# A change to a kernel

A Trainium2 kernel in Tile for eight cores. Each change is traced through the code before it is run; then its result is given, and at the end why.

## The inputs

From the reference program:

~~~python
kernel_name = 'mk_prb_d1_jaxref_r8_9a3f7e'
_drawn_inputs = setup_float32
def setup_float32(seed: int=0):
    np.random.seed(seed)
    _w = jnp.asarray
    def _L0_attn_setup():
        import jax, jax.numpy as jnp
        import numpy as np
        B, S, E, H = (4, 256, 128, 16)
        D = E // H
        def _split_heads(x):
            b, s, _ = x.shape
            return x.reshape(b, s, H, D).transpose(0, 2, 1, 3)
        key = jax.random.key(0)
        ks = jax.random.split(key, 6)
        scale = 1.0 / np.sqrt(E)
        return {'inputs': jax.random.normal(ks[0], (B, S, E), dtype=jnp.float32), 'Wq': jax.random.normal(ks[1], (E, E), dtype=jnp.float32) * scale, 'bq': jnp.zeros((E,), dtype=jnp.float32), 'Wk': jax.random.normal(ks[2], (E, E), dtype=jnp.float32) * scale, 'bk': jnp.zeros((E,), dtype=jnp.float32), 'Wv': jax.random.normal(ks[3], (E, E), dtype=jnp.float32) * scale, 'bv': jnp.zeros((E,), dtype=jnp.float32), 'Wo': jax.random.normal(ks[4], (E, E), dtype=jnp.float32) * scale, 'bo': jnp.zeros((E,), dtype=jnp.float32)}
    _L0_attn_in = _L0_attn_setup()
    def _L0_ffn_setup():
        import jax, jax.numpy as jnp
        import numpy as np
        TOP_K = 2
        key = jax.random.key(0)
        k0, k1, k2, k3, k4 = jax.random.split(key, 5)
        B, S, D, H, E = (4, 256, 128, 256, 8)
        x = jax.random.normal(k0, (B, S, D), dtype=jnp.float32)
        router_w = jax.random.normal(k1, (E, D), dtype=jnp.float32) * D ** (-0.5)
        w_gate = jax.random.normal(k2, (E, D, H), dtype=jnp.float32) * D ** (-0.5)
        w_up = jax.random.normal(k3, (E, D, H), dtype=jnp.float32) * D ** (-0.5)
        w_down = jax.random.normal(k4, (E, H, D), dtype=jnp.float32) * H ** (-0.5)
        return {'x': x, 'router_w': router_w, 'w_gate': w_gate, 'w_up': w_up, 'w_down': w_down}
    _L0_ffn_in = _L0_ffn_setup()
    _d = {'L0_attn_inputs': _L0_attn_in['inputs'], 'L0_attn_Wq': _L0_attn_in['Wq'], 'L0_attn_bq': _L0_attn_in['bq'], 'L0_attn_Wk': _L0_attn_in['Wk'], 'L0_attn_bk': _L0_attn_in['bk'], 'L0_attn_Wv': _L0_attn_in['Wv'], 'L0_attn_bv': _L0_attn_in['bv'], 'L0_attn_Wo': _L0_attn_in['Wo'], 'L0_attn_bo': _L0_attn_in['bo'], 'L0_ffn_router_w': _L0_ffn_in['router_w'], 'L0_ffn_w_gate': _L0_ffn_in['w_gate'], 'L0_ffn_w_up': _L0_ffn_in['w_up'], 'L0_ffn_w_down': _L0_ffn_in['w_down']}
    _x0 = _d['L0_attn_inputs']
    _d['L0_attn_inputs'] = jax.random.normal(jax.random.fold_in(jax.random.key(0), 1), (4, 1024, 128), dtype=_x0.dtype)
    del _x0
    return _d
def setup_float32(seed=0):
    import zlib
    import numpy as np
    out = dict(_drawn_inputs(seed))
    spreads = {'L0_attn_bq': (0.0, 0.8),
     'L0_attn_bk': (0.0, 0.8),
     'L0_attn_bv': (0.0, 0.1),
     'L0_attn_bo': (0.0, 0.1)}
    factors = {}
    for name, (base, spread) in spreads.items():
        noise = np.random.default_rng([zlib.crc32(name.encode()), seed]).standard_normal(out[name].shape)
        drawn = base * np.exp(spread * noise) if base else spread * noise
        out[name] = jnp.asarray(drawn.astype(out[name].dtype))
    for name, factor in factors.items():
        out[name] = (out[name] * factor).astype(out[name].dtype)
    return out
def setup_inputs():
    return {k: jnp.asarray(v).astype(jnp.bfloat16) for k, v in setup_float32(0).items()}
~~~

## The kernel

This version passes the check below.

~~~python
import concourse.bass as bass
from concourse import mybir
from concourse.libnrt import (
    PhysicalAddress,
    get_dma_mask_from_physical,
    logical_to_physical_core_id,
)
F32 = mybir.dt.float32
BF16 = mybir.dt.bfloat16
I32 = mybir.dt.int32
ALU = mybir.AluOpType
ACT = mybir.ActivationFunctionType
AX = mybir.AxisListType
SAFE_SCORE = 70.0
def input_shard_spec():
    return {"L0_attn_inputs": (("core_a", "core_b"), None, None)}
def _constants(nc, cp):
    ident = cp.tile([128, 128], BF16, name="ident")
    nc.gpsimd.memset(ident[:], 1.0)
    nc.gpsimd.affine_select(
        out=ident[:], in_=ident[:], compare_op=ALU.is_equal, fill=0.0,
        base=0, pattern=[[-1, 128]], channel_multiplier=1,
    )
    scr = cp.tile([128, 2], F32, name="scr")
    nc.gpsimd.memset(scr[:], 1e-5)
    vext = cp.tile([128, 8, 16, 9], BF16, name="vext")
    nc.gpsimd.memset(vext[:], 1.0)
    recv = cp.tile([128, 8, 512], BF16, name="recv")
    nc.gpsimd.memset(recv[:], 0.0)
    return ident, scr, vext, recv
def kernel(tc, ins, outs):
    nc = tc.nc
    out = outs[0]
    x_in = ins["L0_attn_inputs"]
    Wq, Wk, Wv, Wo = (ins["L0_attn_" + n] for n in ("Wq", "Wk", "Wv", "Wo"))
    bq, bk, bv, bo = (ins["L0_attn_" + n] for n in ("bq", "bk", "bv", "bo"))
    rw, wg, wu, wd = (ins["L0_ffn_" + n] for n in ("router_w", "w_gate", "w_up", "w_down"))
    PE, DVE, POOL, SP, ACTE = (
        mybir.EngineType.PE,
        mybir.EngineType.DVE,
        mybir.EngineType.Pool,
        mybir.EngineType.SP,
        mybir.EngineType.Activation,
    )
    INV = 1.0 / (8.0**0.5)
    with (
        tc.sbuf_pool(name="const", bufs=1) as cp,
        tc.sbuf_pool(name="pp", bufs=6) as ppool,
        tc.sbuf_pool(name="hp", bufs=3) as hpool,
        tc.psum_pool(name="ps", bufs=3) as ps,
        tc.psum_pool(name="pw", bufs=1) as pw,
        tc.psum_pool(name="po", bufs=1) as po,
        tc.manual_schedule(),
        tc.collective(
            replica_groups=[list(range(8))], shared_outs=[(consts := _constants(nc, cp))[3][:]], sems=3
        ) as cc,
    ):
        ident, scr, vext, recv = consts
        x_sb = cp.tile([128, 2, 4, 128], BF16, name="x_sb")
        nc.sync.dma_start(out=x_sb[:], in_=x_in[0].rearrange("(h p j) d -> p h j d", h=2, p=128, j=4))
        wqk = cp.tile([128, 2, 128], BF16, name="wqk")
        wg_sb = cp.tile([128, 8, 256], BF16, name="wg_sb")
        nc.sync.dma_start(out=wg_sb[:, 0:2], in_=wg[0:2].rearrange("e d h -> d e h"))
        nc.sync.dma_start(out=wqk[:, 1], in_=Wk[:, :])
        nc.sync.dma_start(out=wqk[:, 0], in_=Wq[:, :])
        bqk = cp.tile([128, 2], BF16, name="bqk")
        nc.scalar.dma_start(out=bqk[:, 0:1], in_=bq[:].unsqueeze(1))
        nc.scalar.dma_start(out=bqk[:, 1:2], in_=bk[:].unsqueeze(1))
        nc.sync.dma_start(out=wg_sb[:, 2:8], in_=wg[2:8].rearrange("e d h -> d e h"))
        wvo = cp.tile([128, 2, 128], BF16, name="wvo")
        nc.sync.dma_start(out=wvo[:, 0], in_=Wv[:, :])
        bvo_bc = cp.tile([128, 2, 128], BF16, name="bvo_bc")
        nc.sync.dma_start(out=bvo_bc[:, 0], in_=bv[:].unsqueeze(0).to_broadcast([128, 128]))
        rw_sb = cp.tile([8, 128], BF16, name="rw_sb")
        nc.sync.dma_start(out=rw_sb[:], in_=rw[:, :])
        wu_sb = cp.tile([128, 8, 256], BF16, name="wu_sb")
        nc.sync.dma_start(out=wu_sb[:], in_=wu[:].rearrange("e d h -> d e h"))
        nc.sync.dma_start(out=bvo_bc[:, 1], in_=bo[:].unsqueeze(0).to_broadcast([128, 128]))
        wd_sb = cp.tile([128, 8, 2, 128], BF16, name="wd_sb")
        nc.sync.dma_start(out=wd_sb[:], in_=wd[:].rearrange("e (c p) d -> p e c d", p=128))
        nc.sync.dma_start(out=wvo[:, 1], in_=Wo[:, :])
        ones = cp.tile([128, 512], BF16, name="ones")
        nc.vector.memset(ones[:], 1.0)
        half = nc.partition_id(engines=[DVE]) % 2
        bcol = cp.tile([128, 2], F32, name="bcol")
        nc.gpsimd.tensor_copy(out=bcol[:], in_=bqk[:])
        nc.scalar.activation(scr[:, 0:1], scr[:, 1:2], ACT.Sqrt)
        idv = ident[:].rearrange("p (g s d) -> p s g d", g=4, s=4)
        km = cp.tile([128, 4], F32, name="km")
        nc.vector.tensor_reduce(out=km[:], in_=idv, axis=AX.XY, op=ALU.add)
        kone = cp.tile([128, 5], F32, name="kone")
        nc.vector.tensor_reduce(out=kone[:, 0:4], in_=idv[:, :, :, 0], axis=AX.X, op=ALU.add)
        nc.vector.tensor_copy(out=kone[:, 4:5], in_=kone[:, 0:1])
        qm = cp.tile([128, 4], F32, name="qm")
        nc.vector.tensor_scalar(
            out=qm[:], in0=kone[:, 1:5], scalar1=-1.0, scalar2=1.0, op0=ALU.mult, op1=ALU.add
        )
        blk = cp.tile([128, 16], F32, name="blk")
        nc.vector.tensor_reduce(
            out=blk[:], in_=ident[:].rearrange("p (h d) -> p h d", d=8), axis=AX.X, op=ALU.add
        )
        warm = ps.tile([128, 2, 512], F32, name="warm", tag="s")
        for i in range(16):
            nc.tensor.matmul(warm[:, i % 2], lhsT=ones[:, 0:128], rhs=ones[:], start=True, stop=True)
        xs = cp.tile([128, 2, 4, 128], BF16, name="xs")
        stats = cp.tile([128, 8, 6], F32, name="stats")
        mv = cp.tile([128, 8, 2], F32, name="mv")
        rstd = cp.tile([128, 8], F32, name="rstd")
        xn = cp.tile([128, 2, 4, 128], BF16, name="xn")
        xnT = cp.tile([128, 2, 512], BF16, name="xnT")
        std = cp.tile([128, 8], F32, name="std")
        def ln_stats(h):
            nc.vector.tensor_copy(out=xs[:, h], in_=x_sb[:, bass.ds(1 - half if h else half, 1)].squeeze(1))
            for j in range(4):
                nc.vector.bn_stats(out=stats[:, 4 * h + j], in_=xs[:, h, j])
            for j in range(4):
                nc.vector.bn_aggr(out=mv[:, 4 * h + j], in_=stats[:, 4 * h + j])
            nc.scalar.activation(
                std[:, 4 * h : 4 * h + 4], mv[:, 4 * h : 4 * h + 4, 1], ACT.Sqrt, bias=scr[:, 1:2]
            )
        def ln_apply(h):
            nc.vector.reciprocal(rstd[:, 4 * h : 4 * h + 4], std[:, 4 * h : 4 * h + 4])
            for j in range(4):
                i = 4 * h + j
                nc.vector.tensor_scalar(
                    out=xn[:, h, j], in0=xs[:, h, j], scalar1=mv[:, i, 0:1], scalar2=rstd[:, i : i + 1],
                    op0=ALU.subtract, op1=ALU.mult,
                )
        ln_stats(0)
        ln_stats(1)
        nc.scalar.activation(scr[:, 0:1], scr[:, 1:2], ACT.Silu)
        ln_apply(0)
        xnTm = xnT[:, 0]
        qc = cp.tile([128, 512], BF16, name="qc")
        kc = cp.tile([128, 2, 512], BF16, name="kc")
        qT = cp.tile([128, 4, 512], BF16, name="qT")
        kT = cp.tile([128, 4, 2, 512], BF16, name="kT")
        sg = cp.tile([128, 16, 512], BF16, name="sg")
        def xtrans(h, pool, tag):
            tp = pool.tile([128, 4, 128], BF16, name="tp", tag=tag)
            for j in range(4):
                nc.tensor.transpose(tp[:, j], xn[:, h, j], ident[:])
            return tp
        def kproj(h, pool, tag):
            w = pool.tile([128, 512], F32, name="w", tag=tag)
            nc.tensor.matmul(w[:], lhsT=wqk[:, 1], rhs=xnT[:, h], start=True, stop=True)
            return w
        def gate_silu(c0):
            gp = ps.tile([128, 2, 512], F32, name="gp", tag="s")
            for c in (c0, c0 + 1):
                nc.tensor.matmul(
                    gp[:, c - c0], lhsT=wg_sb[:, c // 2, (c % 2) * 128 : (c % 2 + 1) * 128], rhs=xnTm,
                    start=True, stop=True,
                )
            nc.scalar.activation(sg[:, c0 : c0 + 2], gp[:], ACT.Silu)
        def kset(eng, s, h):
            eng.tensor_scalar(
                out=kT[:, s, h], in0=kc[:, h], scalar1=km[:, s : s + 1], scalar2=kone[:, s + 1 : s + 2],
                op0=ALU.mult, op1=ALU.add,
            )
        def qset(eng, s):
            eng.tensor_scalar(
                out=qT[:, s], in0=qc[:], scalar1=qm[:, s : s + 1], scalar2=0.0, op0=ALU.mult, op1=ALU.add
            )
        xmT = cp.tile([128, 4, 128], BF16, name="xmT")
        rwT = cp.tile([128, 8], BF16, name="rwT")
        def xtr():
            tr = pw.tile([128, 5, 128], BF16, name="tr", tag="w")
            for j in range(4):
                nc.tensor.transpose(tr[:, j], xs[:, 0, j], ident[:])
            nc.tensor.transpose(tr[:, 4, 0:8], rw_sb[:], ident[0:8, 0:8])
            nc.vector.tensor_copy(out=xmT[:], in_=tr[:, 0:4])
            nc.vector.tensor_copy(out=rwT[:], in_=tr[:, 4, 0:8])
        lgc = cp.tile([128, 5, 8], F32, name="lgc")
        lg = cp.tile([128, 4, 8], F32, name="lg")
        mw = cp.tile([128, 4, 8], F32, name="mw")
        mx8 = cp.tile([128, 4, 8], F32, name="mx8")
        rep = cp.tile([128, 4, 8], F32, name="rep")
        sel = cp.tile([128, 4, 8], F32, name="sel")
        th = cp.tile([128, 4, 8], F32, name="th")
        gs = cp.tile([128, 4], F32, name="gs")
        gate = cp.tile([128, 4, 8], BF16, name="gate")
        def logits():
            w = po.tile([128, 5, 8], F32, name="w", tag="o")
            for j in range(4):
                nc.tensor.matmul(w[:, j], lhsT=xmT[:, j], rhs=rwT[:], start=True, stop=True)
            nc.tensor.matmul(w[:, 4], lhsT=ones[:, 0:128], rhs=rwT[:], start=True, stop=True)
            nc.vector.tensor_copy(out=lgc[:], in_=w[:])
            nc.vector.tensor_tensor(
                out=mw[:], in0=mv[:, 0:4, 0].unsqueeze(2).to_broadcast([128, 4, 8]),
                in1=lgc[:, 4].unsqueeze(1).to_broadcast([128, 4, 8]), op=ALU.mult,
            )
            nc.vector.tensor_tensor(out=lg[:], in0=lgc[:, 0:4], in1=mw[:], op=ALU.subtract)
            nc.vector.tensor_tensor(
                out=lg[:], in0=lg[:], in1=rstd[:, 0:4].unsqueeze(2).to_broadcast([128, 4, 8]), op=ALU.mult
            )
        def gates():
            nc.vector.tensor_scalar(out=th[:], in0=th[:], scalar1=1.0, scalar2=0.5, op0=ALU.add, op1=ALU.mult)
            nc.vector.tensor_tensor(out=th[:], in0=th[:], in1=sel[:], op=ALU.mult)
            nc.vector.reduce_sum(out=gs[:], in_=th[:], axis=AX.X)
            nc.vector.tensor_scalar_add(gs[:], gs[:], 1e-10)
            nc.vector.reciprocal(gs[:], gs[:])
            nc.vector.tensor_tensor(
                out=gate[:], in0=th[:], in1=gs[:].unsqueeze(2).to_broadcast([128, 4, 8]), op=ALU.mult
            )
        tp = xtrans(0, pw, "w")
        nc.vector.tensor_copy(out=xnT[:, 0], in_=tp[:].rearrange("p j t -> p (j t)"))
        ln_apply(1)
        gate_silu(0)
        ko = kproj(0, po, "o")
        gate_silu(2)
        cq = pw.tile([128, 512], F32, name="cq", tag="w")
        nc.tensor.matmul(cq[:], lhsT=wqk[:, 0], rhs=xnTm, start=True, stop=True)
        gate_silu(4)
        nc.vector.tensor_scalar(out=kc[:, 0], in0=ko[:], scalar1=bcol[:, 1:2], scalar2=None, op0=ALU.add)
        nc.vector.tensor_scalar(out=qc[:], in0=cq[:], scalar1=bcol[:, 0:1], scalar2=None, op0=ALU.add)
        tp = xtrans(1, po, "o")
        nc.vector.tensor_copy(out=xnT[:, 1], in_=tp[:].rearrange("p j t -> p (j t)"))
        gate_silu(6)
        xtr()
        ko = kproj(1, pw, "w")
        gate_silu(8)
        logits()
        gate_silu(10)
        nc.scalar.activation(th[:], lg[:], ACT.Tanh, scale=0.5)
        nc.vector.tensor_scalar(out=kc[:, 1], in0=ko[:], scalar1=bcol[:, 1:2], scalar2=None, op0=ALU.add)
        for c0 in (12, 14):
            gate_silu(c0)
        nc.scalar.activation(scr[:, 0:1], scr[:, 1:2], ACT.Exp)
        am = cp.tile([128, 2], F32, name="am")
        for j in range(4):
            nc.vector.max(out=mx8[:, j], in_=lg[:, j])
        nc.vector.tensor_reduce(out=am[:, 0:1], in_=qc[:], axis=AX.X, op=ALU.max, apply_absolute_value=True)
        nc.vector.memset(mx8[:, :, 2:8], 3.0e38)
        nc.vector.tensor_reduce(
            out=am[:, 1:2], in_=kc[:].rearrange("p a b -> p (a b)"), axis=AX.X, op=ALU.max,
            apply_absolute_value=True,
        )
        for j in range(2):
            nc.vector.match_replace(out=rep[:, j], in_to_replace=mx8[:, j], in_values=lg[:, j], imm_value=-3.0e38)
        pr = cp.tile([128, 1], F32, name="pr")
        nc.vector.tensor_tensor(out=pr[:], in0=am[:, 0:1], in1=am[:, 1:2], op=ALU.mult)
        for j in range(2, 4):
            nc.vector.match_replace(out=rep[:, j], in_to_replace=mx8[:, j], in_values=lg[:, j], imm_value=-3.0e38)
        bd_ps = po.tile([1, 16], F32, name="bd_ps", tag="o")
        nc.tensor.matmul(bd_ps[:], lhsT=pr[:], rhs=blk[:], start=True, stop=True)
        bmax = cp.tile([1, 1], F32, name="bmax")
        nc.vector.reduce_max(out=bmax[:], in_=bd_ps[:], axis=AX.X)
        nc.vector.tensor_tensor(out=sel[:], in0=rep[:], in1=lg[:], op=ALU.not_equal)
        okf = cp.tile([1, 1], I32, name="okf")
        nc.vector.tensor_scalar(out=okf[:], in0=bmax[:], scalar1=SAFE_SCORE / INV, scalar2=None, op0=ALU.is_le)
        kset(nc.gpsimd, 0, 0)
        qset(nc.gpsimd, 0)
        kset(nc.gpsimd, 0, 1)
        for s in (1, 2, 3):
            for h in range(2):
                kset(nc.gpsimd, s, h)
            qset(nc.gpsimd, s)
        def vproj(h):
            w = (po if h else pw).tile([128, 512], F32, name="w", tag="o" if h else "w")
            for j in range(4):
                nc.tensor.matmul(
                    w[:, j * 128 : (j + 1) * 128], lhsT=xnT[:, h, j * 128 : (j + 1) * 128], rhs=wvo[:, 0],
                    start=True, stop=True,
                )
            nc.vector.tensor_tensor(
                out=vext[:, 4 * h : 4 * h + 4, :, 0:8],
                in0=w[:].rearrange("p (b h d) -> p b h d", h=16, d=8),
                in1=bvo_bc[:, 0].rearrange("p (h d) -> p h d", d=8).unsqueeze(1).to_broadcast([128, 4, 16, 8]),
                op=ALU.add,
            )
        gT = cp.tile([8, 512], BF16, name="gT")
        gD = nc.dram_tensor("gD", [8, 512], BF16)
        gB = cp.tile([128, 8, 512], BF16, name="gB")
        xge = cp.tile([128, 8, 512], BF16, name="xge")
        xbo = cp.tile([128, 4, 128], F32, name="xbo")
        def gate_bc():
            w = pw.tile([8, 512], F32, name="w", tag="w")
            for j in range(4):
                nc.tensor.matmul(
                    w[:, j * 128 : (j + 1) * 128], lhsT=gate[:, j], rhs=ident[:], start=True, stop=True
                )
            nc.vector.tensor_copy(out=gT[:], in_=w[:])
            nc.sync.dma_start(out=gD[:], in_=gT[:])
            for e in range(0, 8, 4):
                nc.sync.dma_start(
                    out=gB[:, e : e + 4], in_=gD[e : e + 4].unsqueeze(0).to_broadcast([128, 4, 512])
                )
            nc.gpsimd.tensor_tensor(
                out=xbo[:], in0=xs[:, 0], in1=bvo_bc[:, 1].unsqueeze(1).to_broadcast([128, 4, 128]), op=ALU.add
            )
        def scale_x(e):
            nc.vector.tensor_tensor(out=xge[:, e], in0=gB[:, e], in1=xnTm, op=ALU.mult)
        hT = cp.tile([128, 16, 512], BF16, name="hT")
        def up(c):
            w = pw.tile([128, 512], F32, name="w", tag="w")
            nc.tensor.matmul(
                w[:], lhsT=wu_sb[:, c // 2, (c % 2) * 128 : (c % 2 + 1) * 128], rhs=xge[:, c // 2],
                start=True, stop=True,
            )
            nc.vector.tensor_tensor(out=hT[:, c], in0=sg[:, c], in1=w[:], op=ALU.mult)
        res = cp.tile([128, 4, 128], F32, name="res")
        accs = {}
        def down(hf, c):
            if c == 0:
                accs[hf] = pw.tile([128, 2, 128], F32, name="acc", tag="w")
            for j in range(2):
                q0 = (2 * hf + j) * 128
                nc.tensor.matmul(
                    accs[hf][:, j], lhsT=hT[:, c, q0 : q0 + 128], rhs=wd_sb[:, c // 2, c % 2],
                    start=(c == 0 and j == 0), stop=(c == 15 and j == 1), skip_group_check=True,
                )
            if c == 15:
                nc.vector.tensor_tensor(
                    out=res[:, 2 * hf : 2 * hf + 2], in0=accs[hf][:], in1=xbo[:, 2 * hf : 2 * hf + 2], op=ALU.add
                )
        ok = nc.values_load(okf[0:1, 0:1], engines=[PE, DVE], min_val=0, max_val=1)
        with tc.If(ok == 0, preferred_fallthrough_block=False):
            for j in range(4):
                nm = hpool.tile([128, 4, 4, 32], BF16, name="nm")
                nc.vector.memset(nm[:], 0.0)
                for h in range(16):
                    g, s = divmod(h, 4)
                    r = 8 * ((s + 1) % 4)
                    m2 = hpool.tile([128, 2], F32, name="m2")
                    for kk in range(2):
                        sc = pw.tile([128, 512], F32, name="sc", tag="w")
                        nc.tensor.matmul(
                            sc[:],
                            lhsT=qT[32 * g : 32 * g + 32, s, j * 128 : (j + 1) * 128],
                            rhs=kT[32 * g : 32 * g + 32, s, kk],
                            start=True, stop=True,
                        )
                        nc.vector.tensor_reduce(out=m2[:, kk : kk + 1], in_=sc[:], axis=AX.X, op=ALU.max)
                    nc.vector.tensor_reduce(
                        out=nm[:, s, g, r : r + 1], in_=m2[:], axis=AX.X, op=ALU.max, negate=True,
                    )
                nt = pw.tile([128, 4, 128], BF16, name="nt", tag="w")
                for s in range(4):
                    nc.tensor.transpose(nt[:, s], nm[:, s].rearrange("p g c -> p (g c)"), ident[:])
                nc.vector.tensor_tensor(
                    out=qT[:, :, j * 128 : (j + 1) * 128], in0=qT[:, :, j * 128 : (j + 1) * 128],
                    in1=nt[:], op=ALU.add,
                )
        pieces = [(0, 256), (256, 128), (384, 128)]
        quads = [(p, s, i) for p, (_, n) in enumerate(pieces) for s in range(4) for i in range(n // 64)]
        NQ = len(quads)
        last = {p: max(k for k, t in enumerate(quads) if t[0] == p) for p in range(3)}
        o_ps = {}
        outb = cp.tile([128, 4, 128], BF16, name="outb")
        at = cp.tile([128, 4, 16, 8], BF16, name="at")
        atT = cp.tile([128, 4, 128], BF16, name="atT")
        def scores(k):
            p, s, i = quads[k]
            q0, n = pieces[p]
            st = [ps.tile([128, 2, 512], F32, name="st", tag="s") for _ in range(2)]
            m = 512 // n
            for b in range(m):
                kb = m * i + b
                for g in range(4):
                    nc.tensor.matmul(
                        st[g // 2][:, g % 2, b * n : (b + 1) * n],
                        lhsT=kT[32 * g : 32 * g + 32, s, kb // 4, (kb % 4) * 128 : (kb % 4 + 1) * 128],
                        rhs=qT[32 * g : 32 * g + 32, s, q0 : q0 + n],
                        start=True, stop=True,
                    )
            return st
        def pvmul(k, pts):
            p, s, i = quads[k]
            _, n = pieces[p]
            m = 512 // n
            for g in range(4):
                h = 4 * g + s
                fresh = p not in o_ps
                if fresh:
                    o_ps[p] = po.tile([128, n // 128, 16, 9], F32, name="o_ps", tag="o")
                for b in range(m):
                    for j in range(n // 128):
                        nc.tensor.matmul(
                            o_ps[p][:, j, h],
                            lhsT=pts[g // 2][:, g % 2, b * n + j * 128 : b * n + (j + 1) * 128],
                            rhs=vext[:, m * i + b, h],
                            start=fresh, stop=(k == last[p] and g == 3 and b == m - 1 and j == n // 128 - 1),
                            skip_group_check=True,
                        )
                        fresh = False
            if i == n // 64 - 1:
                nj, j0 = n // 128, pieces[p][0] // 128
                o = o_ps[p][:].rearrange("p j (g s) d -> p j g s d", s=4)[:, :, :, s]
                a = at[:, j0 : j0 + nj].rearrange("p j (g s) d -> p j g s d", s=4)[:, :, :, s]
                rl = hpool.tile([128, nj, 4, 1], F32, name="rl")
                nc.vector.reciprocal(rl[:], o[:, :, :, 8:9])
                nc.vector.tensor_tensor(
                    out=a, in0=o[:, :, :, 0:8], in1=rl[:].to_broadcast([128, nj, 4, 8]), op=ALU.mult
                )
        def attr(p):
            j0, nj = pieces[p][0] // 128, pieces[p][1] // 128
            atp = pw.tile([128, nj, 128], BF16, name="atp", tag="w")
            for j in range(nj):
                nc.tensor.transpose(atp[:, j], at[:, j0 + j].rearrange("p h d -> p (h d)"), ident[:])
            nc.vector.tensor_copy(out=atT[:, j0 : j0 + nj], in_=atp[:])
        def finish(p):
            j0, nj = pieces[p][0] // 128, pieces[p][1] // 128
            w = pw.tile([128, nj, 128], F32, name="w", tag="w")
            for j in range(nj):
                nc.tensor.matmul(w[:, j], lhsT=atT[:, j0 + j], rhs=wvo[:, 1], start=True, stop=True)
            nc.vector.tensor_tensor(
                out=outb[:, j0 : j0 + nj], in0=w[:], in1=res[:, j0 : j0 + nj], op=ALU.add,
            )
        ov = out[:].rearrange("b (h p j) d -> p (b h) (j d)", h=2, p=128, j=4)
        def gather(p):
            q0, n = pieces[p]
            mine = outb[:].rearrange("p j d -> p (j d)")[:, q0 : q0 + n]
            nc.sync.dma_start(out=ov[:, 0, q0 : q0 + n], in_=mine)
            for arm in tc.SwitchCoreId([POOL], n=128):
                base = arm.logical - arm.logical % 8
                phys = [logical_to_physical_core_id(base + k, arm.node_id_4) % 128 for k in range(8)]
                masks = [get_dma_mask_from_physical(phys[k], phys[0]) for k in range(8)]
                r = arm.logical % 8
                if r == 0:
                    if p == 0:
                        cc.wait_entry_barrier(synchronizes=[recv[:]])
                    cc.wait_inc(
                        cc.sems[p], sum(m.bit_count() for m in masks[1:]), acquire=[recv[:, :, q0 : q0 + n]]
                    )
                else:
                    to = PhysicalAddress.from_phys(phys[0], node_id=arm.node_id_4)
                    cc.remote_dma(
                        recv[:, r, q0 : q0 + n], mine,
                        remote_sem=cc.sems[p], pid=to.pnc, routing_id=to.rid, dma_engine_mask=masks[r],
                    )
            nc.sync.dma_start(out=ov[:, 1:8, q0 : q0 + n], in_=recv[:, 1:8, q0 : q0 + n])
        late = {
            0: [(vproj, 0), (vproj, 1), (gates,), (gate_bc,)],
            3: [(scale_x, e) for e in range(4)],
            4: [(scale_x, e) for e in range(4, 8)],
        }
        ups = [(up, c) for c in range(16)]
        side = []
        for hf in range(2):
            side += [(down, hf, c) for c in range(16)]
            if hf == 0:
                side += ["half", (attr, 0), (finish, 0), "send"]
        cost = {down: 220, attr: 250, finish: 250}
        UP0 = 5
        def run(items, budget):
            while items and budget > 0:
                it = items.pop(0)
                if it == "half":
                    if k <= last[0] + 1:
                        items.insert(0, it)
                        return
                elif it == "send":
                    gather(0)
                else:
                    it[0](*it[1:])
                    budget -= cost.get(it[0], 0)
        nxt = scores(0)
        prev = None
        for k in range(NQ):
            sts, pts = nxt, []
            for st in sts:
                pt = ppool.tile([128, 2, 512], BF16, name="pt")
                nc.scalar.activation(pt[:], st[:], ACT.Exp, scale=INV)
                pts.append(pt)
            if prev is not None:
                pvmul(*prev)
                if prev[0] == last[1]:
                    run(side, 1e9)
                    attr(1)
                    finish(1)
                    gather(1)
            prev = (k, pts)
            if not ups:
                run(side, 200)
            elif k >= UP0 and k % 2:
                f, c = ups.pop(0)
                f(c)
            if k + 1 < NQ:
                nxt = scores(k + 1)
            for f, *a in late.get(k, []):
                f(*a)
            if k >= UP0:
                if ups:
                    f, c = ups.pop(0)
                    f(c)
                else:
                    run(side, 400)
        run(side, 1e9)
        pvmul(*prev)
        attr(2)
        finish(2)
        gather(2)
~~~

## The check

Each version is built for the chip and then run in the instruction-level simulator with its race detector on. The run must end, and the outputs must be finite and agree with the reference within bounds. A version can fail by a data race, a semaphore race, a deadlock, NaN or inf, wrong values, a read of memory that it has not written, or a refusal by the build. The simulator fills memory that was never written with NaN and refuses most reads of bytes that still belong to an earlier tile. Tile gives a tile its slot at its first write; tiles of one tag take their slots in the order in which the code first writes them, while other ready work may be reordered; a deadlock over slots is found when the kernel is built. The race detector takes semaphore waits and drains, with what follows from them, as order. Queue order serves between TensorE's matmuls and transposes, except in the row-tile case below; on another engine it does not order a compute instruction's write after an earlier compute instruction's read, whatever the distance. It also counts as data races, when nothing orders them, two engines on one PSUM bank and 32-partition quadrant, reads included; two matmuls from different row tiles of one tiling mode into one bank and quadrant; and two Pool instructions in which different Q7 cores both read or both write the same 16 partitions, the cores being counted from each operand's start partition. A wait on an engine's compute instruction covers its earlier compute instructions. Most reads of SBUF or PSUM bytes last written under another tensor's name are refused, padding included.

## Change 1, to the kernel above

~~~diff
--- before.py
+++ after.py
@@ -100,37 +100,32 @@
             out=blk[:], in_=ident[:].rearrange("p (h d) -> p h d", d=8), axis=AX.X, op=ALU.add
         )
         warm = ps.tile([128, 2, 512], F32, name="warm", tag="s")
-        for i in range(16):
+        for i in range(10):
             nc.tensor.matmul(warm[:, i % 2], lhsT=ones[:, 0:128], rhs=ones[:], start=True, stop=True)
         xs = cp.tile([128, 2, 4, 128], BF16, name="xs")
-        stats = cp.tile([128, 8, 6], F32, name="stats")
-        mv = cp.tile([128, 8, 2], F32, name="mv")
-        rstd = cp.tile([128, 8], F32, name="rstd")
+        stats = cp.tile([128, 2, 4, 6], F32, name="stats")
+        mv = cp.tile([128, 2, 4, 2], F32, name="mv")
+        rstd = cp.tile([128, 2, 4], F32, name="rstd")
+        std = cp.tile([128, 4], F32, name="std")
+        vare = cp.tile([128, 4], F32, name="vare")
+        mhalf = cp.tile([128, 4], F32, name="mhalf")
+        nc.vector.memset(mhalf[:], -0.5)
         xn = cp.tile([128, 2, 4, 128], BF16, name="xn")
         xnT = cp.tile([128, 2, 512], BF16, name="xnT")
-        std = cp.tile([128, 8], F32, name="std")
-        def ln_stats(h):
-            nc.vector.tensor_copy(out=xs[:, h], in_=x_sb[:, bass.ds(1 - half if h else half, 1)].squeeze(1))
-            for j in range(4):
-                nc.vector.bn_stats(out=stats[:, 4 * h + j], in_=xs[:, h, j])
-            for j in range(4):
-                nc.vector.bn_aggr(out=mv[:, 4 * h + j], in_=stats[:, 4 * h + j])
-            nc.scalar.activation(
-                std[:, 4 * h : 4 * h + 4], mv[:, 4 * h : 4 * h + 4, 1], ACT.Sqrt, bias=scr[:, 1:2]
-            )
-        def ln_apply(h):
-            nc.vector.reciprocal(rstd[:, 4 * h : 4 * h + 4], std[:, 4 * h : 4 * h + 4])
-            for j in range(4):
-                i = 4 * h + j
-                nc.vector.tensor_scalar(
-                    out=xn[:, h, j], in0=xs[:, h, j], scalar1=mv[:, i, 0:1], scalar2=rstd[:, i : i + 1],
-                    op0=ALU.subtract, op1=ALU.mult,
-                )
-        ln_stats(0)
-        ln_stats(1)
-        nc.scalar.activation(scr[:, 0:1], scr[:, 1:2], ACT.Silu)
-        ln_apply(0)
         xnTm = xnT[:, 0]
+        def own(h):
+            return x_sb[:, bass.ds(1 - half if h else half, 1)].squeeze(1)
+        def ln_apply(h, j):
+            nc.vector.tensor_scalar(
+                out=xn[:, h, j], in0=xs[:, h, j], scalar1=mv[:, h, j, 0:1], scalar2=rstd[:, h, j : j + 1],
+                op0=ALU.subtract, op1=ALU.mult,
+            )
+        def bn_stats(h, src):
+            for j in range(4):
+                nc.vector.bn_stats(out=stats[:, h, j], in_=src[:, j])
+        def bn_aggr(h):
+            for j in range(4):
+                nc.vector.bn_aggr(out=mv[:, h, j], in_=stats[:, h, j])
         qc = cp.tile([128, 512], BF16, name="qc")
         kc = cp.tile([128, 2, 512], BF16, name="kc")
         qT = cp.tile([128, 4, 512], BF16, name="qT")
@@ -141,9 +136,9 @@
             for j in range(4):
                 nc.tensor.transpose(tp[:, j], xn[:, h, j], ident[:])
             return tp
-        def kproj(h, pool, tag):
+        def proj(i, h, pool, tag):
             w = pool.tile([128, 512], F32, name="w", tag=tag)
-            nc.tensor.matmul(w[:], lhsT=wqk[:, 1], rhs=xnT[:, h], start=True, stop=True)
+            nc.tensor.matmul(w[:], lhsT=wqk[:, i], rhs=xnT[:, h], start=True, stop=True)
             return w
         def gate_silu(c0):
             gp = ps.tile([128, 2, 512], F32, name="gp", tag="s")
@@ -153,24 +148,21 @@
                     start=True, stop=True,
                 )
             nc.scalar.activation(sg[:, c0 : c0 + 2], gp[:], ACT.Silu)
-        def kset(eng, s, h):
-            eng.tensor_scalar(
+        def kset(s, h):
+            nc.gpsimd.tensor_scalar(
                 out=kT[:, s, h], in0=kc[:, h], scalar1=km[:, s : s + 1], scalar2=kone[:, s + 1 : s + 2],
                 op0=ALU.mult, op1=ALU.add,
             )
-        def qset(eng, s):
-            eng.tensor_scalar(
+        def qset(s):
+            nc.gpsimd.tensor_scalar(
                 out=qT[:, s], in0=qc[:], scalar1=qm[:, s : s + 1], scalar2=0.0, op0=ALU.mult, op1=ALU.add
             )
+        def bias(dst, w, i):
+            nc.vector.tensor_scalar(out=dst, in0=w[:], scalar1=bcol[:, i : i + 1], scalar2=None, op0=ALU.add)
+        def flat(t):
+            return t[:].rearrange("p j t -> p (j t)")
         xmT = cp.tile([128, 4, 128], BF16, name="xmT")
         rwT = cp.tile([128, 8], BF16, name="rwT")
-        def xtr():
-            tr = pw.tile([128, 5, 128], BF16, name="tr", tag="w")
-            for j in range(4):
-                nc.tensor.transpose(tr[:, j], xs[:, 0, j], ident[:])
-            nc.tensor.transpose(tr[:, 4, 0:8], rw_sb[:], ident[0:8, 0:8])
-            nc.vector.tensor_copy(out=xmT[:], in_=tr[:, 0:4])
-            nc.vector.tensor_copy(out=rwT[:], in_=tr[:, 4, 0:8])
         lgc = cp.tile([128, 5, 8], F32, name="lgc")
         lg = cp.tile([128, 4, 8], F32, name="lg")
         mw = cp.tile([128, 4, 8], F32, name="mw")
@@ -180,82 +172,85 @@
         th = cp.tile([128, 4, 8], F32, name="th")
         gs = cp.tile([128, 4], F32, name="gs")
         gate = cp.tile([128, 4, 8], BF16, name="gate")
-        def logits():
-            w = po.tile([128, 5, 8], F32, name="w", tag="o")
-            for j in range(4):
-                nc.tensor.matmul(w[:, j], lhsT=xmT[:, j], rhs=rwT[:], start=True, stop=True)
-            nc.tensor.matmul(w[:, 4], lhsT=ones[:, 0:128], rhs=rwT[:], start=True, stop=True)
-            nc.vector.tensor_copy(out=lgc[:], in_=w[:])
-            nc.vector.tensor_tensor(
-                out=mw[:], in0=mv[:, 0:4, 0].unsqueeze(2).to_broadcast([128, 4, 8]),
-                in1=lgc[:, 4].unsqueeze(1).to_broadcast([128, 4, 8]), op=ALU.mult,
-            )
-            nc.vector.tensor_tensor(out=lg[:], in0=lgc[:, 0:4], in1=mw[:], op=ALU.subtract)
-            nc.vector.tensor_tensor(
-                out=lg[:], in0=lg[:], in1=rstd[:, 0:4].unsqueeze(2).to_broadcast([128, 4, 8]), op=ALU.mult
-            )
-        def gates():
-            nc.vector.tensor_scalar(out=th[:], in0=th[:], scalar1=1.0, scalar2=0.5, op0=ALU.add, op1=ALU.mult)
-            nc.vector.tensor_tensor(out=th[:], in0=th[:], in1=sel[:], op=ALU.mult)
-            nc.vector.reduce_sum(out=gs[:], in_=th[:], axis=AX.X)
-            nc.vector.tensor_scalar_add(gs[:], gs[:], 1e-10)
-            nc.vector.reciprocal(gs[:], gs[:])
-            nc.vector.tensor_tensor(
-                out=gate[:], in0=th[:], in1=gs[:].unsqueeze(2).to_broadcast([128, 4, 8]), op=ALU.mult
-            )
+        am = cp.tile([128, 3], F32, name="am")
+        pr = cp.tile([128, 1], F32, name="pr")
+        bmax = cp.tile([1, 1], F32, name="bmax")
+        okf = cp.tile([1, 1], I32, name="okf")
+        def amax(i, src):
+            nc.vector.tensor_reduce(
+                out=am[:, i : i + 1], in_=src, axis=AX.X, op=ALU.max, apply_absolute_value=True
+            )
+        def match(j):
+            nc.vector.match_replace(out=rep[:, j], in_to_replace=mx8[:, j], in_values=lg[:, j], imm_value=-3.0e38)
+        bn_stats(0, own(0))
+        bn_aggr(0)
+        nc.scalar.activation(std[:], mv[:, 0, :, 1], ACT.Sqrt, bias=scr[:, 1:2])
+        nc.scalar.activation(scr[:, 0:1], scr[:, 1:2], ACT.Silu)
+        nc.vector.tensor_copy(out=xs[:, 0], in_=own(0))
+        nc.vector.tensor_copy(out=xs[:, 1], in_=own(1))
+        nc.vector.reciprocal(rstd[:, 0], std[:])
+        for j in range(4):
+            ln_apply(0, j)
         tp = xtrans(0, pw, "w")
-        nc.vector.tensor_copy(out=xnT[:, 0], in_=tp[:].rearrange("p j t -> p (j t)"))
-        ln_apply(1)
+        nc.vector.tensor_copy(out=xnTm, in_=flat(tp))
         gate_silu(0)
-        ko = kproj(0, po, "o")
+        ko = proj(1, 0, po, "o")
+        bn_stats(1, xs[:, 1])
+        bn_aggr(1)
+        nc.vector.tensor_scalar_add(vare[:], mv[:, 1, :, 1], 1e-5)
+        nc.gpsimd.tensor_tensor(out=rstd[:, 1], in0=vare[:], in1=mhalf[:], op=ALU.pow)
+        bias(kc[:, 0], ko, 1)
         gate_silu(2)
-        cq = pw.tile([128, 512], F32, name="cq", tag="w")
-        nc.tensor.matmul(cq[:], lhsT=wqk[:, 0], rhs=xnTm, start=True, stop=True)
+        cq = proj(0, 0, pw, "w")
+        bias(qc[:], cq, 0)
         gate_silu(4)
-        nc.vector.tensor_scalar(out=kc[:, 0], in0=ko[:], scalar1=bcol[:, 1:2], scalar2=None, op0=ALU.add)
-        nc.vector.tensor_scalar(out=qc[:], in0=cq[:], scalar1=bcol[:, 0:1], scalar2=None, op0=ALU.add)
+        gate_silu(6)
+        for j in range(4):
+            ln_apply(1, j)
+        tr = pw.tile([128, 5, 128], BF16, name="tr", tag="w")
+        for j in range(4):
+            nc.tensor.transpose(tr[:, j], xs[:, 0, j], ident[:])
+        nc.tensor.transpose(tr[:, 4, 0:8], rw_sb[:], ident[0:8, 0:8])
+        nc.vector.tensor_copy(out=xmT[:], in_=tr[:, 0:4])
+        nc.vector.tensor_copy(out=rwT[:], in_=tr[:, 4, 0:8])
+        gate_silu(8)
         tp = xtrans(1, po, "o")
-        nc.vector.tensor_copy(out=xnT[:, 1], in_=tp[:].rearrange("p j t -> p (j t)"))
-        gate_silu(6)
-        xtr()
-        ko = kproj(1, pw, "w")
-        gate_silu(8)
-        logits()
+        nc.vector.tensor_copy(out=xnT[:, 1], in_=flat(tp))
         gate_silu(10)
+        ko = proj(1, 1, pw, "w")
+        w = po.tile([128, 5, 8], F32, name="w", tag="o")
+        for j in range(4):
+            nc.tensor.matmul(w[:, j], lhsT=xmT[:, j], rhs=rwT[:], start=True, stop=True)
+        nc.tensor.matmul(w[:, 4], lhsT=ones[:, 0:128], rhs=rwT[:], start=True, stop=True)
+        amax(0, qc[:])
+        bias(kc[:, 1], ko, 1)
+        nc.vector.tensor_copy(out=lgc[:], in_=w[:])
+        nc.vector.tensor_tensor(
+            out=mw[:], in0=mv[:, 0, :, 0].unsqueeze(2).to_broadcast([128, 4, 8]),
+            in1=lgc[:, 4].unsqueeze(1).to_broadcast([128, 4, 8]), op=ALU.mult,
+        )
+        amax(1, kc[:, 0])
+        nc.vector.tensor_tensor(out=lg[:], in0=lgc[:, 0:4], in1=mw[:], op=ALU.subtract)
+        amax(2, kc[:, 1])
+        nc.vector.tensor_tensor(
+            out=lg[:], in0=lg[:], in1=rstd[:, 0].unsqueeze(2).to_broadcast([128, 4, 8]), op=ALU.mult
+        )
+        nc.vector.scalar_tensor_tensor(
+            out=pr[:], in0=am[:, 1:2], scalar=am[:, 2:3], in1=am[:, 0:1], op0=ALU.max, op1=ALU.mult
+        )
+        gate_silu(12)
         nc.scalar.activation(th[:], lg[:], ACT.Tanh, scale=0.5)
-        nc.vector.tensor_scalar(out=kc[:, 1], in0=ko[:], scalar1=bcol[:, 1:2], scalar2=None, op0=ALU.add)
-        for c0 in (12, 14):
-            gate_silu(c0)
+        gate_silu(14)
         nc.scalar.activation(scr[:, 0:1], scr[:, 1:2], ACT.Exp)
-        am = cp.tile([128, 2], F32, name="am")
+        for s, h in ((0, 0), (0, -1), (1, 0), (1, -1), (0, 1), (1, 1), (2, 0), (2, 1), (2, -1), (3, 0), (3, 1), (3, -1)):
+            qset(s) if h < 0 else kset(s, h)
+        bd_ps = po.tile([1, 16], F32, name="bd_ps", tag="o")
+        nc.tensor.matmul(bd_ps[:], lhsT=pr[:], rhs=blk[:], start=True, stop=True)
         for j in range(4):
             nc.vector.max(out=mx8[:, j], in_=lg[:, j])
-        nc.vector.tensor_reduce(out=am[:, 0:1], in_=qc[:], axis=AX.X, op=ALU.max, apply_absolute_value=True)
+        nc.vector.reduce_max(out=bmax[:], in_=bd_ps[:], axis=AX.X)
         nc.vector.memset(mx8[:, :, 2:8], 3.0e38)
-        nc.vector.tensor_reduce(
-            out=am[:, 1:2], in_=kc[:].rearrange("p a b -> p (a b)"), axis=AX.X, op=ALU.max,
-            apply_absolute_value=True,
-        )
-        for j in range(2):
-            nc.vector.match_replace(out=rep[:, j], in_to_replace=mx8[:, j], in_values=lg[:, j], imm_value=-3.0e38)
-        pr = cp.tile([128, 1], F32, name="pr")
-        nc.vector.tensor_tensor(out=pr[:], in0=am[:, 0:1], in1=am[:, 1:2], op=ALU.mult)
-        for j in range(2, 4):
-            nc.vector.match_replace(out=rep[:, j], in_to_replace=mx8[:, j], in_values=lg[:, j], imm_value=-3.0e38)
-        bd_ps = po.tile([1, 16], F32, name="bd_ps", tag="o")
-        nc.tensor.matmul(bd_ps[:], lhsT=pr[:], rhs=blk[:], start=True, stop=True)
-        bmax = cp.tile([1, 1], F32, name="bmax")
-        nc.vector.reduce_max(out=bmax[:], in_=bd_ps[:], axis=AX.X)
-        nc.vector.tensor_tensor(out=sel[:], in0=rep[:], in1=lg[:], op=ALU.not_equal)
-        okf = cp.tile([1, 1], I32, name="okf")
         nc.vector.tensor_scalar(out=okf[:], in0=bmax[:], scalar1=SAFE_SCORE / INV, scalar2=None, op0=ALU.is_le)
-        kset(nc.gpsimd, 0, 0)
-        qset(nc.gpsimd, 0)
-        kset(nc.gpsimd, 0, 1)
-        for s in (1, 2, 3):
-            for h in range(2):
-                kset(nc.gpsimd, s, h)
-            qset(nc.gpsimd, s)
         def vproj(h):
             w = (po if h else pw).tile([128, 512], F32, name="w", tag="o" if h else "w")
             for j in range(4):
@@ -263,6 +258,8 @@
                     w[:, j * 128 : (j + 1) * 128], lhsT=xnT[:, h, j * 128 : (j + 1) * 128], rhs=wvo[:, 0],
                     start=True, stop=True,
                 )
+            return w
+        def vbias(h, w):
             nc.vector.tensor_tensor(
                 out=vext[:, 4 * h : 4 * h + 4, :, 0:8],
                 in0=w[:].rearrange("p (b h d) -> p b h d", h=16, d=8),
@@ -295,10 +292,12 @@
         def up(c):
             w = pw.tile([128, 512], F32, name="w", tag="w")
             nc.tensor.matmul(
-                w[:], lhsT=wu_sb[:, c // 2, (c % 2) * 128 : (c % 2 + 1) * 128], rhs=xge[:, c // 2],
-                start=True, stop=True,
+                w[:], lhsT=wu_sb[:, c // 2, (c % 2) * 128 : (c % 2 + 1) * 128],
+                rhs=xnTm if c < NPLAIN else xge[:, c // 2], start=True, stop=True,
             )
             nc.vector.tensor_tensor(out=hT[:, c], in0=sg[:, c], in1=w[:], op=ALU.mult)
+        def scale_h(c):
+            nc.gpsimd.tensor_tensor(out=hT[:, c], in0=hT[:, c], in1=gB[:, c // 2], op=ALU.mult)
         res = cp.tile([128, 4, 128], F32, name="res")
         accs = {}
         def down(hf, c):
@@ -314,6 +313,8 @@
                 nc.vector.tensor_tensor(
                     out=res[:, 2 * hf : 2 * hf + 2], in0=accs[hf][:], in1=xbo[:, 2 * hf : 2 * hf + 2], op=ALU.add
                 )
+        NPLAIN = 4
+        vw = [vproj(0), vproj(1)]
         ok = nc.values_load(okf[0:1, 0:1], engines=[PE, DVE], min_val=0, max_val=1)
         with tc.If(ok == 0, preferred_fallthrough_block=False):
             for j in range(4):
@@ -322,20 +323,18 @@
                 for h in range(16):
                     g, s = divmod(h, 4)
                     r = 8 * ((s + 1) % 4)
-                    m2 = hpool.tile([128, 2], F32, name="m2")
+                    sc = ps.tile([128, 2, 512], F32, name="sc", tag="s")
                     for kk in range(2):
-                        sc = pw.tile([128, 512], F32, name="sc", tag="w")
                         nc.tensor.matmul(
-                            sc[:],
+                            sc[:, kk],
                             lhsT=qT[32 * g : 32 * g + 32, s, j * 128 : (j + 1) * 128],
                             rhs=kT[32 * g : 32 * g + 32, s, kk],
                             start=True, stop=True,
                         )
-                        nc.vector.tensor_reduce(out=m2[:, kk : kk + 1], in_=sc[:], axis=AX.X, op=ALU.max)
                     nc.vector.tensor_reduce(
-                        out=nm[:, s, g, r : r + 1], in_=m2[:], axis=AX.X, op=ALU.max, negate=True,
+                        out=nm[:, s, g, r : r + 1], in_=sc[:], axis=AX.XY, op=ALU.max, negate=True,
                     )
-                nt = pw.tile([128, 4, 128], BF16, name="nt", tag="w")
+                nt = ps.tile([128, 4, 128], BF16, name="nt", tag="s")
                 for s in range(4):
                     nc.tensor.transpose(nt[:, s], nm[:, s].rearrange("p g c -> p (g c)"), ident[:])
                 nc.vector.tensor_tensor(
@@ -430,19 +429,34 @@
                         remote_sem=cc.sems[p], pid=to.pnc, routing_id=to.rid, dma_engine_mask=masks[r],
                     )
             nc.sync.dma_start(out=ov[:, 1:8, q0 : q0 + n], in_=recv[:, 1:8, q0 : q0 + n])
+        def gates():
+            for j in range(4):
+                match(j)
+            nc.vector.tensor_scalar(out=th[:], in0=th[:], scalar1=1.0, scalar2=0.5, op0=ALU.add, op1=ALU.mult)
+            vbias(0, vw[0])
+            nc.vector.tensor_tensor(out=sel[:], in0=rep[:], in1=lg[:], op=ALU.not_equal)
+            vbias(1, vw[1])
+            nc.vector.tensor_tensor(out=th[:], in0=th[:], in1=sel[:], op=ALU.mult)
+            nc.vector.reduce_sum(out=gs[:], in_=th[:], axis=AX.X)
+            nc.vector.tensor_scalar_add(gs[:], gs[:], 1e-10)
+            nc.vector.reciprocal(gs[:], gs[:])
+            nc.vector.tensor_tensor(
+                out=gate[:], in0=th[:], in1=gs[:].unsqueeze(2).to_broadcast([128, 4, 8]), op=ALU.mult
+            )
         late = {
-            0: [(vproj, 0), (vproj, 1), (gates,), (gate_bc,)],
-            3: [(scale_x, e) for e in range(4)],
-            4: [(scale_x, e) for e in range(4, 8)],
+            0: [(gate_bc,), (up, 0)],
+            1: [(up, 1)],
+            2: [(up, 2)],
+            3: [(up, 3)] + [(scale_x, e) for e in range(2, 4)],
+            4: [(scale_h, c) for c in range(4)] + [(scale_x, e) for e in range(4, 8)],
         }
-        ups = [(up, c) for c in range(16)]
+        ups = [(up, c) for c in range(NPLAIN, 16)]
         side = []
         for hf in range(2):
             side += [(down, hf, c) for c in range(16)]
             if hf == 0:
                 side += ["half", (attr, 0), (finish, 0), "send"]
         cost = {down: 220, attr: 250, finish: 250}
-        UP0 = 5
         def run(items, budget):
             while items and budget > 0:
                 it = items.pop(0)
@@ -455,6 +469,8 @@
                 else:
                     it[0](*it[1:])
                     budget -= cost.get(it[0], 0)
+        todo = [1, 2]
+        gates()
         nxt = scores(0)
         prev = None
         for k in range(NQ):
@@ -465,29 +481,27 @@
                 pts.append(pt)
             if prev is not None:
                 pvmul(*prev)
-                if prev[0] == last[1]:
-                    run(side, 1e9)
-                    attr(1)
-                    finish(1)
-                    gather(1)
             prev = (k, pts)
             if not ups:
                 run(side, 200)
-            elif k >= UP0 and k % 2:
-                f, c = ups.pop(0)
-                f(c)
             if k + 1 < NQ:
                 nxt = scores(k + 1)
             for f, *a in late.get(k, []):
                 f(*a)
-            if k >= UP0:
+            if k >= NPLAIN:
                 if ups:
                     f, c = ups.pop(0)
                     f(c)
                 else:
                     run(side, 400)
+            if k > last[1] and not side and 1 in todo:
+                todo.remove(1)
+                attr(1)
+                finish(1)
+                gather(1)
         run(side, 1e9)
         pvmul(*prev)
-        attr(2)
-        finish(2)
-        gather(2)
+        for p in todo:
+            attr(p)
+            finish(p)
+            gather(p)
~~~

### Trace

1. Hunks in order.
 - `warm` loop drops from 16 matmuls to 10 (PSUM tag "s").
 - `stats`, `mv`, `rstd` become [128,2,4,…]; `std` is [128,4]; `vare` and `mhalf` are new; `own`, `ln_apply`, `bn_stats`, `bn_aggr` replace `ln_stats`.
 - `proj(i, h, …)` replaces `kproj`; `kset`/`qset` are fixed on Pool; `bias` and `flat` are new.
 - The prologue is reordered: `xtr` and `logits` are inlined, `am` is [128,3], `pr` comes from `scalar_tensor_tensor`, and `rstd[:, 1]` from a Pool `pow`.
 - `vproj` is split into matmuls and `vbias`; both `vproj` calls move before the `If`.
 - `up` takes `xnTm` for c < 4; `scale_h` on Pool multiplies `hT[:, 0:4]` by `gB`.
 - In the `If`, `sc` and `nt` move from tag "w" to tag "s"; `m2` goes.
 - `gates` moves after the `If` with match and `vbias`; `late`, `ups` and the loop change; piece 1's tail becomes conditional through `todo`.

2. LayerNorm, own half. `bn_stats(0, own(0))` reads `x_sb[:, bass.ds(half, 1)].squeeze(1)`, [128,4,128], indexed `[:, j]`; the register belongs to DVE and `bn_stats` runs there. `mv[:, 0, :, 1]` is [128,4], matching `std[:]`. Are `xs[:, 0]` and `rstd[:, 0]` written before `ln_apply(0, j)`? Yes: two copies and the `reciprocal` precede it. `scr[:, 1:2]` is the 1e-5 that `_constants` writes; only column 0 is overwritten.

3. LayerNorm, other half. `vare = mv[:, 1, :, 1] + 1e-5`, then `nc.gpsimd.tensor_tensor(out=rstd[:, 1], in0=vare[:], in1=mhalf[:], op=ALU.pow)`. All three are F32 [128,4] in SBUF, so Pool's lack of a PSUM port does not matter. `mhalf` gets -0.5 by a DVE memset first, and the base is at least 1e-5, so no NaN arises. Does Pool accept `pow`? The Trainium skill does not list it; the printed lines show no conflict, so a small risk stays. The readers, `ln_apply(1, j)`, come after and on DVE; Tile supplies the wait.

4. Tag "w" (one slot), in order of first write: `tp`, `cq`, `tr`, `ko` of `proj(1, 1)`, `vw[0]`. Readers in code order: the copy to `xnTm` before `cq`; `bias(qc[:], cq, 0)` before `tr`; both `tr` copies before `ko`; `bias(kc[:, 1], ko, 1)` before `vproj(0)`. Does anything ask for "w" while `vw[0]` lives? The `If` body now takes `ps` for `sc` and `nt`. The next user is `gate_bc` at k=0, after `vbias(0, vw[0])` in `gates()`. No cycle.

5. Tag "o" (one slot): `ko` of `proj(1, 0)`, `tp` of `xtrans(1)`, the logits `w`, `bd_ps`, `vw[1]`, `o_ps[0]`. `bias(kc[:, 0], ko, 1)` precedes `xtrans(1, po, "o")`; the `xnT[:, 1]` copy precedes the logits; the `lgc` copy precedes `bd_ps`; `reduce_max` of `bd_ps` precedes `vproj(1)`; `vbias(1, vw[1])` precedes the first `pvmul`, in trip k=1. Every reader stands before the next writer, so this closes too.

6. Tag "s" has three two-bank slots: 3*2+1+1 = 8 banks, the whole PSUM. In the `If`, each `sc` uses `sc[:, 0]` and `sc[:, 1]`, one bank each, and one DVE reduce over `AX.XY` reads [128,2,512]. Could two row tiles meet in one bank? h=3 (g=0) and h=6 (g=1) share a slot, but h=6 waits for the DVE read that frees it, and that read waited for h=3's matmuls. `nt` is 1 KiB per partition and fits. The first `sc` may wait for a Silu of `gate_silu`, issued on ACT before the `If`; no engine inside has to act first. The max over both halves equals the old two-stage max.

7. Safety bound. `scalar_tensor_tensor` gives max(am1, am2)*am0, where am1 and am2 are the absolute maxima of `kc[:, 0]` and `kc[:, 1]`, and am0 of `qc`. `bias(kc[:, 1], ko, 1)` is before `amax(2, …)`, and `pr` is before the `bd_ps` matmul. The value equals the old product. `okf` is written before `values_load`.

8. Pool's set list has twelve entries: for s = 0..3 both `kset` halves and one `qset`. None is missing or doubled. All operands start at partition 0, so the same core serves the same 16 partitions each time.

9. Router. `mx8` gets four `max`, then its columns 2:8 get 3e38; `match(j)` runs in `gates()` afterwards, for j = 0..3, so `rep` is complete before `sel`. `lg` is not rewritten after its last multiply. `th` comes from Tanh after that multiply. The reshaped `mv[:, 0, :, 0]` and `rstd[:, 0]` are the same numbers as `mv[:, 0:4, 0]` and `rstd[:, 0:4]` were.

10. Experts 0 and 1. `up(c)` for c = 0..3 reads `xnTm`, so `hT[:, c] = sg * (x Wu)`; `scale_h` multiplies by `gB[:, c // 2]`. The gate is a factor per token column and the up projection is linear, so the result equals the old one up to bf16 rounding. `xge[:, 0:2]` is never written; is it read? `rhs=xnTm if c < NPLAIN else xge[:, c // 2]` starts at e = 2, so no. e 2,3 are scaled at k=3 and 4..7 at k=4, before `up(4)` later in trip k=4. `scale_h` (k=4) follows `up(3)` (k=3) and gB's DMA (k=0); its operands are bf16 in SBUF on Pool. Its in-place write has the same pattern as its input.

11. Main loop. `ups` holds c = 4..15, twelve items, one per trip k=4..15. At k=16 `side` starts: budget 200 runs one `down` (220), budget 400 runs two, three per trip. hf 0 has 15 done after k=20; at k=21 the 16th runs, then "half" passes (21 > 16), `attr(0)` and `finish(0)`. k=22: "send", then one plus two `down` of hf 1; 15 are done after k=26; the 16th runs at k=27 and `side` is empty. `accs[hf]` holds the one "w" slot across its sixteen calls; does another "w" tile come between? `ups` ended at k=15, `attr`/`finish` follow c=15, and `attr(1)` waits for `not side`. No.

12. Piece 1. At k=27, `k > last[1]` (23) holds. `pvmul` of quad 23 ran in trip 24, so `at[:, 2]` is complete; `res[:, 2:4]` was written at hf 1's c = 15 in the same trip. `gather(1)` uses `cc.sems[1]`, after `gather(0)` at k=22 and before `gather(2)`; the entry barrier stays in p = 0. `todo` is then [2], so each piece is sent exactly once. Pool's last compute work, `scale_h`, is issued at k=4, before the first receive wait.

13. Weighing. `vext` columns 0:8 are written by `vbias` before quad 0's `pvmul`, and `NPLAIN` and `vw` are bound before the closures using them run. No fault was found. The riskiest new access is the live `vw[0]` in the one-slot tag "w" across the `If`; `sc = ps.tile(…, tag="s")` closes it. The remainder is whether Pool accepts `pow`. The forecast is a pass.

Verdict before the run: it passes the check (chance of passing: 86 in 100).

### Result

The version passed the check.

## Why change 1 passed

A near version deadlocked:

~~~text
concourse.bass_interp.DeadlockException: Deadlock detected!
Tile sc_367 (needed by I-363, BassTileConditionalBlock from kernel.py::319) is waiting for a slot of tag 'w' of pool 'pw' (bufs=1); all of that tag's slots are held by w_342.
If the tiles on a line above must be live at the same time, raise bufs= for their tag or give some of them another tag.
Core 0, ins I-911, InstMatchReplace from kernel.py::184 deadlocked waiting for instruction I-363, BassTileConditionalBlock from kernel.py::319 to start in instruction I-911
Core 0, ins I-912, InstMatchReplace from kernel.py::184 deadlocked waiting for instruction I-911, InstMatchReplace from kernel.py::184 to start in instruction I-912
[cut]
~~~

From that version to this one:

~~~diff
--- before.py
+++ after.py
@@ -324,18 +324,16 @@
                     g, s = divmod(h, 4)
                     r = 8 * ((s + 1) % 4)
-                    m2 = hpool.tile([128, 2], F32, name="m2")
+                    sc = ps.tile([128, 2, 512], F32, name="sc", tag="s")
                     for kk in range(2):
-                        sc = pw.tile([128, 512], F32, name="sc", tag="w")
                         nc.tensor.matmul(
-                            sc[:],
+                            sc[:, kk],
                             lhsT=qT[32 * g : 32 * g + 32, s, j * 128 : (j + 1) * 128],
                             rhs=kT[32 * g : 32 * g + 32, s, kk],
                             start=True, stop=True,
                         )
-                        nc.vector.tensor_reduce(out=m2[:, kk : kk + 1], in_=sc[:], axis=AX.X, op=ALU.max)
                     nc.vector.tensor_reduce(
-                        out=nm[:, s, g, r : r + 1], in_=m2[:], axis=AX.X, op=ALU.max, negate=True,
+                        out=nm[:, s, g, r : r + 1], in_=sc[:], axis=AX.XY, op=ALU.max, negate=True,
                     )
-                nt = pw.tile([128, 4, 128], BF16, name="nt", tag="w")
+                nt = ps.tile([128, 4, 128], BF16, name="nt", tag="s")
                 for s in range(4):
                     nc.tensor.transpose(nt[:, s], nm[:, s].rearrange("p g c -> p (g c)"), ident[:])
~~~

The place most likely to break was the `If` body's PSUM tiles. Change 1 issues `vw = [vproj(0), vproj(1)]` before the `If`, while the readers, `vbias(0, vw[0])` and `vbias(1, vw[1])`, stand in `gates()` after it. So `vw[0]` holds the only slot of tag "w" (`pw`, bufs=1) right through the `If`.

In the near version the body wrote `sc = pw.tile([128, 512], F32, name="sc", tag="w")`. Its message says that `sc_367`, needed by the conditional block, waits for tag 'w', held by `w_342`, and that `I-911`, an `InstMatchReplace`, waits for that block to start. `gates()` begins with `match(j)`, and `vbias` follows it on the same engine. The release of "w" therefore stood behind the block that needed it. The message gives only the name `w`, but tiles of one tag are first written in code order, and the last tile of "w" written before the block is `vw[0]`, so `w_342` is `vw[0]`.

`sc = ps.tile([128, 2, 512], F32, name="sc", tag="s")`, with `nt` moved likewise, breaks the cycle: the earlier holders of "s" are read by Silu activations issued before the `If`. That the tiles of a tag share its `bufs` slots is what the message shows; that such a deadlock is found when the kernel is built is stated under the check. The original kernel called `vproj`, bias included, after the `If`, so no "w" tile stayed unread across it.

The trace in hindsight. The forecast was right. Step 4 decided it, with step 6: it asked whether anything takes "w" while `vw[0]` lives, and found `sc` and `nt` on `ps`. Recounted: 3*2+1+1 = 8 banks; quads 16+8+8 = 32, so last[0] = 15 and last[1] = 23; `ups` 12 items, trips 4 to 15; `down` three per trip, 15 after k=20, "half" passed at k=21, `side` empty at k=27. Step 3 left open whether Pool takes `pow`; the pass settles that for the build and the simulator, while the chip was not run.

To carry over. When the producer of a PSUM tile of a one-slot tag moves ahead of a conditional block and its reader stays behind it, check that no tile inside the block takes a slot of that same tag.
